# A change to a kernel

A Trainium2 kernel in raw Bass. Each change is traced through the code before it is run; then its result is given, and at the end why.

## The inputs

From the reference program:

~~~python
kernel_name = 'mk_flamingo_gated_d2_seqx_r8_1d5e99'
~~~

The reference program's inputs, by name, type and shape:

~~~text
x: float32 [64, 64, 128]
ctx_1024: float32 [64, 64, 128]
mask_BxS2_bk0: bool [64, 64]
g_xattn: float32 [2]
g_ffn: float32 [2]
L0_xattn_ln_x_g: float32 [128]
L0_xattn_ln_x_b: float32 [128]
L0_xattn_ln_l_g: float32 [128]
L0_xattn_ln_l_b: float32 [128]
L0_xattn_q_gamma: float32 [64]
L0_xattn_k_gamma: float32 [64]
L0_xattn_W_q: float32 [128, 128]
L0_xattn_W_kv: float32 [128, 256]
L0_xattn_W_out: float32 [128, 128]
L0_xattn_b_out: float32 [128]
L0_ffn_norm_g: float32 [128]
L0_ffn_norm_b: float32 [128]
L0_ffn_slot_g: float32 [128]
L0_ffn_slot_b: float32 [128]
L0_ffn_scale: float32 [1]
L0_ffn_slot_embeds: float32 [16, 64, 128]
L0_ffn_Wg: float32 [16, 128, 256]
L0_ffn_bg: float32 [16, 256]
L0_ffn_Wu: float32 [16, 128, 256]
L0_ffn_bu: float32 [16, 256]
L0_ffn_Wd: float32 [16, 256, 128]
L0_ffn_bd: float32 [16, 128]
L1_xattn_gamma_media: float32 [128]
L1_xattn_beta_media: float32 [128]
L1_xattn_gamma_lat: float32 [128]
L1_xattn_beta_lat: float32 [128]
L1_xattn_Wq: float32 [128, 1024]
L1_xattn_bq: float32 [1024]
L1_xattn_Wkv: float32 [128, 2048]
L1_xattn_bkv: float32 [2048]
L1_xattn_Wo: float32 [1024, 128]
L1_xattn_bo: float32 [128]
L1_ffn_router_w: float32 [8, 128]
L1_ffn_w_gate: float32 [8, 256, 128]
L1_ffn_w_up: float32 [8, 256, 128]
L1_ffn_w_down: float32 [8, 128, 256]
~~~

## The kernel

This version passes the check below. Parts that the changes do not touch are left out, as marked.

~~~python
from contextlib import ExitStack
import concourse.bass as bass
from concourse import mybir
F32 = mybir.dt.float32
F32R = mybir.dt.float32r
U8 = mybir.dt.uint8
U32 = mybir.dt.uint32
ALU = mybir.AluOpType
ACT = mybir.ActivationFunctionType
AX = mybir.AxisListType
P = 128
BATCHES = 64
SEQ = 64
D = 128
PAIRS = BATCHES // 2
OB = 8
OP = OB // 2
OT = OB * SEQ
OCTETS = BATCHES // OB
# ... lines 20 to 22 left out
def need(eng, sem, count):
    if isinstance(count, int) and count <= 0:
        return
    eng.wait_ge(sem, count)
# ... lines 27 to 34 left out
def has_core(o):
    return not (isinstance(o, int) and o < 0)
# ... lines 37 to 40 left out
def all_rows(vector):
    return vector.partition_broadcast(P)
def over(ap, n, at):
    ap = ap.unsqueeze(at)
    shape = list(ap.shape)
    shape[at] = n
    return ap.to_broadcast(shape)
class Chip:
    def __init__(self, nc, ins, out, keep):
        self.nc, self.ins, self.out, self.keep = nc, ins, out, keep
        sb = self.sb(keep)
        self.x = sb("x", [P, PAIRS, D])
        self.bn = sb("x_bn", [P, PAIRS, 6])
# ... lines 54 to 60 left out
    def sb(self, ctx):
        def make(name, shape, dt=F32):
            return ctx.enter_context(self.nc.sbuf_tensor(name, shape, dt))
        return make
# ... lines 65 to 83 left out
def stage_start(c):
    nc, ins = c.nc, c.ins
    with ExitStack() as ctx:
        sb, sem = c.sb(ctx), c.sem(ctx)
        graw = sb("gates_raw", [P, 4])
        loaded, gate_loaded = [sem(f"x_loaded{n}") for n in range(4)], sem("gates_loaded")
        zeroed = sem("ident_zeroed")
        block = ctx.enter_context(nc.Block())
        @block.sync
        def _(sp):
# ... lines 94 to 96 left out
            for g in range(4):
                src = ins["g_ffn" if g % 2 else "g_xattn"][g // 2:g // 2 + 1]
                sp.dma_start(graw[:, g:g + 1], src.partition_broadcast(P)).then_inc(gate_loaded, 16)
        @block.gpsimd
        def _(pool):
            pool.memset(c.ident[:], 0.0).then_inc(zeroed, 1)
            pool.wait_ge(zeroed, 1)
# ... lines 104 to 110 left out
        def _(dve):
            for t in range(PAIRS):
                if t % (PAIRS // 4) == 0:
                    dve.wait_ge(loaded[t // (PAIRS // 4)], 16)
                dve.bn_stats(c.bn[:, t, :], c.x[:, t, :])
def stage_attention0(c):
    nc, ins = c.nc, c.ins
    HEADS, DH = 2, 64
    with ExitStack() as ctx:
        sb, sem = c.sb(ctx), c.sem(ctx)
# ... lines 121 to 130 left out
        mask_raw = sb("mask_raw", [1, BATCHES * SEQ], U8)
        bias = sb("mask_bias", [1, BATCHES * SEQ])
        ones = sb("ones_row0", [1, P])
        xh, ch = sb("x_hat0", [P, OP, D]), sb("ctx_hat0", [P, OP, D])
# ... lines 135 to 147 left out
        oT = sb("oT0", [P, OB, SEQ])
        fresh = sb("x_fresh0", [P, OP, D])
        bn = sb("bn_a", [P, OP, 6])
        X, K = c.bank(ctx, "psX", [P, OB, P], 2), c.bank(ctx, "psK", [P, OB // 2, 2 * D], 2)
        S, T = c.bank(ctx, "psS", [P, OB, P], 2), c.bank(ctx, "psT", [P, OB, P], 2)
        names = ("wq_loaded cols_loaded mask_loaded ctx_bn ctx_aggr inv_a inv_b inv_done bias_a "
                 "mask_ready gam_ready gbout_ready zeroed ones_ready x_hat ctx_hat tx kv_in kv_proj kv_copied q_proj "
                 "q_copied squared sum_sq root root_max root_inv kn qn kt qt kT_ready qT_ready sim neg_max shifted "
                 "exped row_sum row_inv probs_normed pt probsT av oT_ready out_proj x_biased x_new bn aggr")
# ... lines 157 to 159 left out
        def half_of(g):
            return slice(g * OB // 2, (g + 1) * OB // 2)
        @block.sync
        def _(sp):
            for n in range(4):
                r = slice(n * PAIRS // 4, (n + 1) * PAIRS // 4)
# ... lines 166 to 168 left out
            for h in range(HEADS):
                r = slice(h * DH, (h + 1) * DH)
                sp.dma_start(gam_raw[r, :], column(ins["L0_xattn_q_gamma"])).then_inc(s["cols_loaded"], 16)
                sp.dma_start(gam[r, 1:2], column(ins["L0_xattn_k_gamma"])).then_inc(s["cols_loaded"], 16)
            sp.dma_start(bout[:], all_rows(ins["L0_xattn_b_out"])).then_inc(s["cols_loaded"], 16)
# ... lines 174 to 179 left out
        def _(pool):
            pool.memset(ones[:], 1.0).then_inc(s["ones_ready"], 1)
            for i in range(2):
                pool.memset(qT[i][:], 0.0).then_inc(s["zeroed"], 1)
# ... lines 184 to 189 left out
            pool.tensor_scalar(bias[:], bias[:], -MASKED, MASKED, ALU.mult, ALU.add).then_inc(s["mask_ready"], 1)
            pool.wait_ge(s["gbout_ready"], 1)
            def body(o, par):
                if has_core(o):
                    for g in range(2):
                        need(pool, s["row_inv"], 2 * o + g + 1)
                        r = half_of(g)
                        pool.tensor_tensor(pr[:, r, :], pr[:, r, :], over(rs[:, r], P, 2), ALU.mult
                                           ).then_inc(s["probs_normed"], 1)
                if has_core(o):
                    need(pool, s["x_hat"], o + 1)
                    xo = c.x[:, bass.ds(4 * o, OP), :]
                    pool.tensor_tensor(xo, xo, over(gbout[:], OP, 1), ALU.add).then_inc(s["x_biased"], 1)
            walk(pool, body)
        @block.vector
        def _(dve):
# ... lines 206 to 219 left out
            def finish(o):
                need(dve, s["out_proj"], o + 1)
                need(dve, s["x_biased"], o + 1)
                xo = c.x[:, bass.ds(4 * o, OP), :]
                dve.scalar_tensor_tensor(fresh[:], T[:, 0:OP, :], c.gates[:, 0:1], xo, ALU.mult, ALU.add
                                         ).then_inc(s["x_new"], 1)
                keep_fresh(c, dve, o, fresh, bn, s["x_new"], s["bn"])
            def body(o, par):
                h = o + 1
                if has_head(o):
                    need(dve, s["tx"], h)
                    for p in range(OP):
                        t = 4 * h + p
                        last = dve.tensor_scalar(xh[:, p, :], c.x[:, t, :], c.stats[:, t, 0:1], c.inv[:, bass.ds(t, 1)],
# ... lines 234 to 240 left out
                if not isinstance(o, int) or o > 0:
                    finish(o - 1)
                if has_core(o):
                    need(dve, s["pt"], o)
                    for g in range(2):
# ... lines 246 to 249 left out
                        dve.tensor_tensor(pr[:, r, :], S[:, r, :], over(nmax[:, r], P, 2), ALU.add
                                          ).then_inc(s["shifted"], 1)
                    for g in range(2):
                        r = half_of(g)
                        need(dve, s["exped"], 2 * o + g + 1)
                        dve.tensor_reduce(rs[:, r], pr[:, r, :], AX.X, ALU.add).then_inc(s["row_sum"], 1)
                        need(dve, s["row_sum"], 2 * o + g + 1)
                        dve.reciprocal(rs[:, r], rs[:, r]).then_inc(s["row_inv"], 1)
                if has_head(o):
                    k = kv[1 - par][:, :, 0:D]
                    parts = [(k[:, half_of(0), :], sq_k[:, half_of(0), :], slice(0, 8)), (q[:], sq_q[:], slice(16, 24)),
                             (k[:, half_of(1), :], sq_k[:, half_of(1), :], slice(8, 16))]
                    for n, (src, square, r) in enumerate(parts):
# ... lines 263 to 269 left out
                        dve.tensor_reduce(ss[:, r], square.rearrange("p b (h d) -> p b h d", h=HEADS), AX.X, ALU.add
# ... lines 271 to 278 left out
                    dve.tensor_tensor(kn[:].rearrange("p b (h d) -> p b h d", h=HEADS),
                                      kv[1 - par][:, :, 0:D].rearrange("p b (h d) -> p b h d", h=HEADS),
                                      over(root[:, 0:16].rearrange("p (b h) -> p b h", h=HEADS), DH, 3), ALU.mult
                                      ).then_inc(s["kn"], 1)
                    dve.tensor_tensor(qn[:].rearrange("p b (h d) -> p (b h) d", h=HEADS),
                                      q[:].rearrange("p b (h d) -> p (b h) d", h=HEADS),
                                      over(root[:, 16:24], DH, 2), ALU.mult).then_inc(s["qn"], 1)
            walk(dve, body)
            finish(OCTETS - 1)
        @block.scalar
        def _(act):
# ... lines 290 to 294 left out
            act.wait_ge(s["zeroed"], 2)
            def body(o, par):
                h = o + 1
                if has_head(o):
# ... lines 299 to 301 left out
                    act.activation(kvin[:, :, SEQ:P], X[:, OP:OB, :].rearrange("p t (b n) -> p (t b) n", b=2),
# ... lines 303 to 305 left out
                    act.activation(kvin[:, :, 0:SEQ], X[:, 0:OP, :].rearrange("p t (b n) -> p (t b) n", b=2),
                                   ACT.Identity, bias=cols[:, 1:2], scale=cols[:, 0:1]).then_inc(s["kv_in"], 1)
                if has_core(o):
# ... lines 309 to 312 left out
                if has_head(o):
# ... lines 314 to 317 left out
                    act.copy(kv[1 - par][:, 0:OB // 2, :], K[:]).then_inc(s["kv_copied"], 1)
# ... lines 319 to 321 left out
                    act.copy(q[:], X[:, 0:OP, :]).then_inc(s["q_copied"], 1)
                if has_head(o):
                    need(act, s["kv_proj"], 2 * h + 2)
                    act.copy(kv[1 - par][:, OB // 2:OB, :], K[:]).then_inc(s["kv_copied"], 1)
                if has_core(o):
                    need(act, s["pt"], o + 1)
                    need(act, s["av"], o)
                    for g in range(2):
                        act.copy(pT[:, half_of(g), :], T[:, half_of(g), :]).then_inc(s["probsT"], 1)
# ... lines 331 to 335 left out
                if has_core(o):
                    need(act, s["av"], o + 1)
                    need(act, s["out_proj"], o)
                    act.copy(oT[0:DH, :, :], S[0:DH, :, 0:SEQ])
                    act.copy(oT[DH:P, :, :], S[DH:P, :, SEQ:P]).then_inc(s["oT_ready"], 1)
                if has_head(o):
# ... lines 342 to 345 left out
                    for hd in range(HEADS):
                        r = slice(hd * DH, (hd + 1) * DH)
                        last = act.activation(
                            qT[1 - par][r, :, hd * SEQ:(hd + 1) * SEQ],
                            K[r, 0:2, :].rearrange("p a (t n) -> p (a t) n", n=SEQ),
# ... lines 351 to 354 left out
        def _(pe):
            pe.wait_ge(s["wq_loaded"], 48)
            def body(o, par):
                h = o + 1
                if has_head(o):
# ... lines 360 to 364 left out
                    for p in range(OP):
                        last = pe.transpose(X[:, OP + p, :], xh[:, p, :], c.ident[:])
                    last.then_inc(s["tx"], 1)
                if has_core(o):
                    need(pe, s["kT_ready"], o + 1)
                    need(pe, s["qT_ready"], o + 1)
                    if isinstance(o, int) and o == 0:
# ... lines 372 to 374 left out
                    for b in range(OB):
                        pe.matmul(S[:, b, :], qT[par][:, b, :], kT[par][:, b, :], start=True, stop=False)
                        last = pe.matmul(S[:, b, 0:SEQ], ones[:], bias[0:1, bass.ds((8 * o + b) * SEQ, SEQ)],
# ... lines 378 to 394 left out
                if has_core(o):
# ... lines 396 to 400 left out
                if has_core(o):
# ... lines 402 to 423 left out
def stage_experts0(c):
    nc, ins = c.nc, c.ins
    E, F = 16, 2 * P
    CH = E // 2
    EH = 2 * E
    LAST = CH * OCTETS - 1
    with ExitStack() as ctx:
        sb, sem = c.sb(ctx), c.sem(ctx)
        wg = [sb(f"w_gate_{n}", [P, E, F], F32R) for n in ("hi", "lo")]
# ... lines 433 to 439 stand in the diff
        slot_gb = sb("slot_gb", [P, 2])
        sst, sinv = sb("slot_stats", [P, CH, 2]), sb("slot_inv", [P, CH])
        xh = sb("x_hat1", [P, OP, D])
        xn = [sb(f"x_normed1_{i}", [P, OP, D]) for i in range(2)]
        lnT = [[sb(f"x_normedT_{n}{i}", [P, OT], F32R) for n in ("hi", "lo")] for i in range(2)]
        ca = [sb(f"combine{i}", [P, OP, E * SEQ]) for i in range(2)]
        na, ra = sb("neg_max_c", [P, OP]), [sb(f"combine_inv{i}", [P, OP]) for i in range(2)]
# ... lines 447 to 453 stand in the diff
        eo = [sb(f"expert_out{i}", [P, OP, D]) for i in range(2)]
        fresh, bn = xh, sb("bn_b", [P, OP, 6])
        G = [c.bank(ctx, f"psG{i}") for i in range(2)]
        U = [c.bank(ctx, f"psU{i}") for i in range(2)]
        OUT, DN = c.bank(ctx, "psOut", [P, OP, D]), c.bank(ctx, "psDown", [P, OP, D])
# ... lines 459 to 465 stand in the diff
                 "combined x_new bn")
        s = {n: sem("b_" + n) for n in names.split()}
        block = ctx.enter_context(nc.Block())
        b_rows = eo[0][0:EH, 0:2, :]
        work = gel[0][:, 0:2 * PAIRS].rearrange("p (a t) -> p a t", a=2)
        sbn = gel[1][:, 0:6 * CH].rearrange("p (t n) -> p t n", n=6)
        se_raw = hid[0][:].rearrange("p a (b d) -> p (a b) d", d=D)
        se_hat = hid[1][:].rearrange("p a (b d) -> p (a b) d", d=D)
        se_T = hid[0][:].rearrange("p a n -> p (a n)")
        wg_raw = ca[0][:].rearrange("p t n -> p (t n)").rearrange("p (e f) -> p e f", e=E)
        wu_raw = ca[1][:].rearrange("p t n -> p (t n)").rearrange("p (e f) -> p e f", e=E)
        def exists(o, ch, ahead):
            return not isinstance(o, int) or 0 <= CH * o + ch + ahead <= LAST
        @block.sync
        def _(sp):
            sp.dma_start(se_raw, ins["L0_ffn_slot_embeds"].rearrange("e s d -> (e s) d")
                         .rearrange("(c p) d -> p c d", p=P)).then_inc(s["slots_loaded"], 16)
            for n, name in enumerate(("slot_g", "slot_b")):
                sp.dma_start(slot_cols[:, n:n + 1], column(ins["L0_ffn_" + name])).then_inc(s["vecs_loaded"], 16)
            sp.dma_start(slot_cols[:, 2:3], all_rows(ins["L0_ffn_scale"])).then_inc(s["vecs_loaded"], 16)
            sp.dma_start(ng[:], all_rows(ins["L0_ffn_norm_g"])).then_inc(s["vecs_loaded"], 16)
            sp.dma_start(nb[:], all_rows(ins["L0_ffn_norm_b"])).then_inc(s["vecs_loaded"], 16)
            for n, name in enumerate(("bg", "bu")):
                sp.dma_start(b_rows[:, n, :], ins["L0_ffn_" + name].rearrange("e (h f) -> (e h) f", h=2)
                             ).then_inc(s["rows_loaded"], 16)
# ... lines 491 to 506 stand in the diff
                    if ch == 0 and has_head(o):
                        need(pool, s["x_hat"], o + 2)
# ... lines 509 to 511 left out
                        pool.tensor_tensor(t[:], xh[:], over(ng[:], OP, 1), ALU.mult).then_inc(s["x_scaled"], 1)
                        need(pool, s["x_scaled"], o + 2)
                        pool.tensor_tensor(t[:], t[:], over(nb[:], OP, 1), ALU.add).then_inc(s["x_normed"], 1)
                    if exists(o, ch, 2):
                        need(pool, s["lb_inv"], k + 3)
                        e = eb[ch % 2]
                        pool.tensor_tensor(e[:], e[:], over(rb[:], SEQ, 2), ALU.mult).then_inc(s["eb_normed"], 1)
            walk(pool, body)
        @block.vector
        def _(dve):
            x_stats(c, dve, s["aggr"])
            dve.wait_ge(s["slots_loaded"], 16)
            for t in range(CH):
                dve.bn_stats(sbn[:, t, :], se_raw[:, t, :]).then_inc(s["slot_bn"], 1)
            for t in range(CH):
                dve.wait_ge(s["slot_bn"], t + 1)
                dve.bn_aggr(sst[:, t, :], sbn[:, t, :]).then_inc(s["slot_aggr"], 1)
            dve.wait_ge(s["slot_aggr"], CH)
# ... lines 530 to 532 left out
            dve.reciprocal(sinv[:], work[:, 1, 0:CH]).then_inc(s["inv_done"], 1)
            dve.wait_ge(s["inv_done"], 2)
            for t in range(CH):
# ... lines 536 to 538 left out
            dve.tensor_copy(bcol[:], DN[:, 0, 0:2 * EH]).then_inc(s["b_ready"], 1)
            dve.wait_ge(s["slot_hi"], 1)
            dve.tensor_tensor(seT[1][:], se_T, seT[0][:].bitcast(F32), ALU.subtract).then_inc(s["slot_lo"], 1)
            dve.wait_ge(s["split_hi"], 1)
            dve.tensor_tensor(wg[1][:], wg_raw, wg[0][:].bitcast(F32), ALU.subtract).then_inc(s["split_lo"], 1)
# ... lines 544 to 561 stand in the diff
                need(dve, s["x_normed"], o + 1)
                for p in range(OP):
                    last = dve.scalar_tensor_tensor(fresh[:, p, :], OUT[:, p, :], ra[par][:, p:p + 1],
                                                    c.x[:, 4 * o + p, :], ALU.mult, ALU.add)
                last.then_inc(s["x_new"], 1)
                keep_fresh(c, dve, o, fresh, bn, s["x_new"], s["bn"])
            def body(o, par):
                for ch in range(CH):
# ... lines 570 to 577 stand in the diff
                        scores = M0.rearrange("p (b n) -> p b n", b=OB)
                        dve.tensor_reduce(nm[:], scores, AX.X, ALU.max, negate=True).then_inc(s["lb_max"], 1)
                        need(dve, s["lb_max"], k + 3)
                        need(dve, s["td"], k + 1)
                        dve.tensor_tensor(e[:], scores, over(nm[:], SEQ, 2), ALU.add).then_inc(s["lb_shifted"], 1)
                    if ch == 0 and has_head(o):
                        need(dve, s["x_normed"], o + 1)
                        for p in range(OP):
                            t = 4 * (o + 1) + p
                            last = dve.tensor_scalar(xh[:, p, :], c.x[:, t, :], c.stats[:, t, 0:1],
                                                     c.inv[:, bass.ds(t, 1)], ALU.subtract, ALU.mult)
# ... lines 589 to 596 stand in the diff
                        need(dve, s["sl_hi"], k + 2)
                        need(dve, s["up"], 4 * k)
                        for b in range(2):
                            hi, lo = (sl[i][n][:].rearrange("p e (t b) n -> p e t b n", b=2)[:, :, :, b, :] for n in (0, 1))
                            last = dve.tensor_tensor(
# ... lines 602 to 608 stand in the diff
                        need(dve, s["lb"], 8 * o)
                        t = lnT[1 - par]
                        dve.tensor_tensor(t[1][:], M0, t[0][:].bitcast(F32), ALU.subtract).then_inc(s["lnT_lo"], 1)
# ... lines 612 to 623 left out
                    if exists(o, ch, 2):
                        e = eb[ch % 2]
                        need(dve, s["lb_exp"], k + 3)
                        need(dve, s["eb_normed"], k + 2)
                        dve.tensor_reduce(rb[:], e[:], AX.X, ALU.add).then_inc(s["lb_sum"], 1)
# ... lines 629 to 634 stand in the diff
            for n, wide in enumerate((PAIRS, CH)):
                act.wait_ge(s["inv_a"], n + 1)
                act.activation(work[:, n, 0:wide], work[:, n, 0:wide], ACT.Sqrt).then_inc(s["inv_b"], 1)
# ... lines 638 to 642 left out
            act.copy(seT[0][:], se_T).then_inc(s["slot_hi"], 1)
            act.wait_ge(s["wg_loaded"], 16)
            act.copy(wg[0][:], wg_raw).then_inc(s["split_hi"], 1)
            act.wait_ge(s["wu_loaded"], 16)
# ... lines 647 to 653 stand in the diff
                need(act, s["hidden"], q - 1)
                act.activation(gel[half][:], G[half][:], ACT.Gelu, bias=bcol[:, 0, 4 * ch + 2 * e + half:][:, 0:1]
                               ).then_inc(s["gelu"], 1)
            def body(o, par):
                for ch in range(CH):
                    k = o * CH + ch
                    i = (ch + 1) % 2
                    if has_core(o):
                        gelu(k, 0, ch, 0)
                        gelu(k, 0, ch, 1)
                    if exists(o, ch, 1):
                        need(act, s["td"], k + 2)
                        need(act, s["sl"], k + 1)
                        act.copy(dn[:], M1).then_inc(s["d_ready"], 1)
                    if has_core(o):
                        gelu(k, 1, ch, 0)
# ... lines 670 to 680 stand in the diff
                        need(act, s["sl"], k + 2)
                        need(act, s["up"], 4 * k)
                        need(act, s["sl_lo"], k)
                        for b in range(2):
                            hi = sl[i][0][:].rearrange("p e (t b) n -> p e t b n", b=2)[:, :, :, b, :]
                            last = act.copy(hi, M[:, b, :].rearrange("p (t e n) -> p e t n", t=OP, e=2))
                        last.then_inc(s["sl_hi"], 1)
                    if ch == 1 and has_head(o):
# ... lines 689 to 691 left out
                        act.copy(lnT[1 - par][0][:], M0).then_inc(s["lnT_hi"], 1)
                    if exists(o, ch, 2):
# ... lines 694 to 704 left out
        def _(pe):
            pe.wait_ge(s["rows_loaded"], 32)
            for n in range(2):
                last = pe.transpose(DN[:, 0, n * EH:(n + 1) * EH], b_rows[:, n, :], c.ident[0:EH, 0:EH])
            last.then_inc(s["b_t"], 1)
            pe.wait_ge(s["slot_hat"], CH)
            for t in range(CH):
                last = pe.transpose(M[:, t // OP, (t % OP) * P:(t % OP + 1) * P], se_hat[:, t, :], c.ident[:])
            last.then_inc(s["slot_tx"], 1)
# ... lines 714 to 720 stand in the diff
                need(pe, s["sl_lo"], k + 1)
                x = [sl[ch % 2][n][:, e, :, :].rearrange("p b n -> p (b n)") for n in (0, 1)]
                cols = slice(half * P, (half + 1) * P)
                need(pe, s["gelu"], q - 1)
# ... lines 725 to 746 stand in the diff
                    k = o * CH + ch
                    i = (ch + 1) % 2
# ... lines 749 to 755 stand in the diff
                        if ch == 2 and has_head(o):
                            need(pe, s["lnT_hi"], o + 2)
                            need(pe, s["lnT_lo"], o + 2)
# ... lines 759 to 761 left out
                        c2 = (ch + 2) % CH
                        ln = lnT[par if ch < CH - 2 else 1 - par]
                        product3(pe, M0, [w[:, c2 * P:(c2 + 1) * P] for w in seT], [w[:] for w in ln]
                                 ).then_inc(s["lb"], 1)
                    if has_core(o):
                        gate_up(k, 0, ch, 1)
                    if exists(o, ch, 1):
# ... lines 769 to 771 left out
                        e = eb[i][:].rearrange("p (t b) n -> p t (b n)", b=2)
                        for t in range(OP):
# ... lines 774 to 779 stand in the diff
                        src = ca[par if ch < CH - 1 else 1 - par]
                        c1 = (ch + 1) % CH
                        if c1 == 0:
                            need(pe, s["la_exp"], 4 * (o + 2))
                        for t in range(OP):
# ... lines 785 to 791 stand in the diff
                        if exists(o, ch, 2):
                            need(pe, s["lb_shifted"], k + 3)
                        src = xn[par if ch < CH - 1 else 1 - par]
                        for b in range(OB):
                            r = slice((b % 2) * SEQ, (b % 2 + 1) * SEQ)
                            last = pe.matmul(M[:, b % 2, (b // 2) * P:(b // 2 + 1) * P], src[r, b // 2, :],
# ... lines 798 to 806 stand in the diff
                        need(pe, s["sl_lo"], k + 2)
                        for t in range(OP):
                            last = pe.transpose(M[:, 0, t * P:(t + 1) * P], xn[1 - par][:, t, :], c.ident[:])
                        last.then_inc(s["tx"], 1)
                    if 2 <= ch < 2 + OP and has_head(o):
# ... lines 812 to 817 left out
                        for half in range(2):
                            last = product3(pe, M[:, half, :], [w[:, p * P:(p + 1) * P] for w in lnT[1 - par]],
# ... lines 820 to 825 stand in the diff
    H = 8
    HP = H // 2
    SCALE = float(D) ** -0.5
    with ExitStack() as ctx:
        sb, sem = c.sb(ctx), c.sem(ctx)
# ... lines 831 to 843 left out
        xh, ch = sb("x_hat2", [P, OP, D]), sb("ctx_hat2", [P, OP, D])
        kvT = [sb(f"kv_inT{i}", [P, OB, P]) for i in range(2)]
        kvN = [sb(f"kv_in2_{i}", [P, OB, D]) for i in range(2)]
        lat = [sb(f"latents_{n}", [P, OB, SEQ], F32R) for n in ("hi", "lo")]
        qT = [sb(f"qAT{i}", [P, OB, H, SEQ]) for i in range(2)]
# ... lines 849 to 852 left out
        fresh, bn = sb("x_fresh2", [P, D]), sb("bn_c", [P, 6])
# ... lines 854 to 858 left out
        names = ("w_loaded o_loaded cols_loaded rows_loaded aggr inv_a inv_b inv_done wt wT_ready bt "
                 "b_ready bv_ready a_prod a_raw a_hi a_lo cq_prod cq_ready b_prod bh_ready bo_prod bo_ready gbo_ready "
                 "x_hat ctx_hat tx kvT lat_hi lat_lo kn kvN q q_ready scores neg_max shifted exped row_sum row_inv normed "
                 "tp probsT av yT out x_biased x_new bn x_kept")
# ... lines 863 to 865 left out
        def exists(o, j, back):
            return not isinstance(o, int) or 0 <= OB * o + j - back < BATCHES
        def q_bank(o, h):
            return Y if not has_core(o) and h % 2 else Q
# ... lines 870 to 879 left out
        def _(sp):
            sp.dma_start(b_rows[:, 0, :], ins["L1_xattn_bq"].rearrange("(h d) -> h d", h=H)).then_inc(s["rows_loaded"], 16)
            sp.dma_start(b_rows[:, 1, :], ins["L1_xattn_bkv"][H * D:2 * H * D].rearrange("(h d) -> h d", h=H)
                         ).then_inc(s["rows_loaded"], 16)
# ... lines 884 to 886 left out
            sp.dma_start(bo[:], all_rows(ins["L1_xattn_bo"])).then_inc(s["o_loaded"], 16)
            for n, name in enumerate(("gamma_media", "beta_media", "gamma_lat", "beta_lat")):
                sp.dma_start(cols[:, n:n + 1], column(ins["L1_xattn_" + name])).then_inc(s["cols_loaded"], 16)
            for n in range(4):
                r = slice(n * PAIRS // 4, (n + 1) * PAIRS // 4)
                sp.dma_start(ctx_sb[:, r, :], tokens(ins["ctx_1024"])[:, r, :]).then_inc(ctx_loaded[n], 16)
        @block.gpsimd
        def _(pool):
            pool.wait_ge(s["b_ready"], 1)
            pool.tensor_copy(bv_all[:], over(b_cols[:, 1, :], P, 2)).then_inc(s["bv_ready"], 1)
# ... lines 897 to 899 left out
            def slot(o, par, j):
                n = o * OB + j
                if exists(o, j, 1):
                    need(pool, s["row_inv"], n)
                    p = pr[(j - 1) % 4]
                    pool.tensor_tensor(p[:], p[:], over(rs[:], P, 2), ALU.mult).then_inc(s["normed"], 1)
                if j == 0 and has_head(o):
                    need(pool, s["x_hat"], o + 2)
                    xo = c.x[:, bass.ds(4 * (o + 1), OP), :]
                    pool.tensor_tensor(xo, xo, over(gbo[:], OP, 1), ALU.add).then_inc(s["x_biased"], 1)
                if j == 1 and has_head(o):
# ... lines 911 to 913 left out
                    pool.tensor_tensor(lat[1][:], kvT[1 - par][:, :, SEQ:P], lat[0][:].bitcast(F32), ALU.subtract
# ... lines 915 to 917 left out
        def _(dve):
# ... lines 919 to 923 left out
            def hats(h):
                need(dve, s["tx"], h)
                for p in range(OP):
                    t = OP * h + p
                    last = dve.tensor_scalar(xh[:, p, :], c.x[:, t, :], c.stats[:, t, 0:1],
# ... lines 929 to 953 left out
            dve.tensor_tensor(bo[:], O[:, 0:D], bo[:], ALU.add).then_inc(s["bo_ready"], 1)
            def slot(o, par, j):
                n = o * OB + j
                if j == 0 and has_head(o) and has_core(o):
                    hats(o + 1)
                if exists(o, j, 0):
# ... lines 960 to 963 left out
                    dve.tensor_tensor(pr[j % 4][:], S[j % 2][:], over(nmax[j % 2][:], P, 2), ALU.add).then_inc(s["shifted"], 1)
                if exists(o, j, 1):
                    need(dve, s["exped"], n)
                    need(dve, s["normed"], n - 1)
                    dve.tensor_reduce(rs[:], pr[(j - 1) % 4][:], AX.X, ALU.add).then_inc(s["row_sum"], 1)
                    need(dve, s["row_sum"], n)
                    dve.reciprocal(rs[:], rs[:]).then_inc(s["row_inv"], 1)
                if j % 2 == 1 and exists(o, j, 5):
# ... lines 972 to 975 left out
                    dve.scalar_tensor_tensor(fresh[:], O[:, 0:D], c.gates[:, 2:3], c.x[:, t, :], ALU.mult, ALU.add
                                             ).then_inc(s["x_new"], 1)
                    need(dve, s["x_new"], t + 1)
                    dve.bn_stats(bn[:], fresh[:]).then_inc(s["bn"], 1)
                    dve.tensor_scalar(c.x[:, t, :], fresh[:], 1.0, None, ALU.mult)
                    need(dve, s["bn"], t + 1)
                    dve.tensor_scalar(c.bn[:, t, :], bn[:], 1.0, None, ALU.mult).then_inc(s["x_kept"], 1)
            slots(dve, slot)
        @block.scalar
        def _(act):
# ... lines 986 to 988 left out
            act.copy(a[0][:], a_raw[:]).then_inc(s["a_hi"], 1)
# ... lines 990 to 997 left out
            def slot(o, par, j):
# ... lines 999 to 1001 left out
                if exists(o, j, 0):
                    need(act, s["shifted"], n + 1)
                    act.activation(pr[j % 4][:], pr[j % 4][:], ACT.Exp).then_inc(s["exped"], 1)
                if exists(o, j, 2):
                    need(act, s["tp"], n - 1)
                    need(act, s["av"], n - 3)
                    act.copy(pT[j % 2][:], T[:].rearrange("p a b -> p (a b)")).then_inc(s["probsT"], 1)
                if 2 <= j <= 5 and has_head(o):
                    q_out(o, par, 2 * (j - 2) + 1)
                if exists(o, j, 3):
# ... lines 1012 to 1014 left out
                    act.copy(yT[(m // 2) % 2][:, :, (m % 2) * SEQ:(m % 2 + 1) * SEQ],
                             Y[:].rearrange("p (h n) -> p h n", h=H)).then_inc(s["yT"], 1)
                if j == 0 and has_head(o):
                    need(act, s["tx"], o + 2)
                    need(act, s["scores"], 8 * o)
                    act.activation(kvT[1 - par][:, :, SEQ:P], X[:, OP:OB, :].rearrange("p t (b n) -> p (t b) n", b=2),
                                   ACT.Identity, bias=cols[:, 3:4], scale=cols[:, 2:3]).then_inc(s["kvT"], 1)
                    act.activation(kvT[1 - par][:, :, 0:SEQ], X[:, 0:OP, :].rearrange("p t (b n) -> p (t b) n", b=2),
# ... lines 1023 to 1026 left out
                if j == 2 and has_head(o):
                    need(act, s["kn"], o + 2)
                    need(act, s["av"], 8 * o)
                    act.copy(kvN[1 - par][:], X[:]).then_inc(s["kvN"], 1)
            slots(act, slot)
        @block.tensor
        def _(pe):
            pe.wait_ge(s["rows_loaded"], 32)
# ... lines 1035 to 1064 left out
            def q_in(o, par, h):
                Q = q_bank(o, h)
                need(pe, s["lat_lo"], o + 2)
                need(pe, s["q_ready"], 8 * (o + 1) + h - (not has_core(o)))
                product3(pe, Q[:], [w[:, h, :] for w in a], [w[:].rearrange("p b n -> p (b n)") for w in lat]
                         ).then_inc(s["q"], 1)
            def slot(o, par, j):
                n = o * OB + j
                if exists(o, j, 0):
# ... lines 1074 to 1083 left out
                if j % 2 == 1 and exists(o, j, 5):
# ... lines 1085 to 1091 left out
                if exists(o, j, 2):
# ... lines 1093 to 1099 left out
                if exists(o, j, 3):
# ... lines 1101 to 1105 left out
                if j == 0 and has_head(o):
# ... lines 1107 to 1111 left out
                    for p in range(OP):
                        last = pe.transpose(X[:, OP + p, :], xh[:, p, :], c.ident[:])
# ... lines 1114 to 1121 left out
def stage_experts1(c):
    nc, ins = c.nc, c.ins
    E, HALVES = 8, 2
    WB = E * HALVES // OP
    TAKEN = -3e38
    with ExitStack() as ctx:
        sb, sem = c.sb(ctx), c.sem(ctx)
        raw = [sb(f"w_{n}_raw1", [P, E * HALVES, P]) for n in ("gate", "up", "down")]
        wgu = [[sb(f"w_{n}T_{m}1", [P, E * HALVES, P], F32R) for m in ("hi", "lo")] for n in ("gate", "up")]
        wd = sb("w_downT1", [P, E * HALVES, D])
# ... lines 1132 to 1134 left out
        xh = [sb(f"x_hat3_{i}", [P, OP, D]) for i in range(2)]
# ... lines 1136 to 1140 left out
        top, first = sb("top", [P, 2, PAIRS]), sb("first", [P, PAIRS])
# ... lines 1142 to 1144 left out
        hid = [sb(f"hidden3_{i}", [P, HALVES, OT]) for i in range(2)]
# ... lines 1146 to 1152 left out
        names = ("router_loaded order_ready aggr inv_a inv_b inv_done rt r_hi r_lo wt w_hi w_lo wd_ready x_hat tx "
                 "ln_hi ln_lo lT lT_copied logits copied route ratio cw_ready gate up silu hidden down added")
# ... lines 1155 to 1180 left out
        def _(dve):
# ... lines 1182 to 1214 left out
            for k in range(2):
                dve.tensor_reduce(top[:, k, :], logits[:], AX.X, ALU.max).then_inc(s["route"], 1)
                dve.wait_ge(s["route"], route + 1)
                dve.tensor_tensor(eq[:], logits[:], over(top[:, k, :], E, 2), ALU.is_equal).then_inc(s["route"], 1)
                dve.wait_ge(s["route"], route + 2)
                dve.tensor_tensor(eq[:], eq[:], over(order[:], PAIRS, 1), ALU.mult).then_inc(s["route"], 1)
                dve.wait_ge(s["route"], route + 3)
                dve.tensor_reduce(first[:], eq[:], AX.X, ALU.max).then_inc(s["route"], 1)
                dve.wait_ge(s["route"], route + 4)
                dve.tensor_tensor(taken[k][:], eq[:], over(first[:], E, 2), ALU.is_equal).then_inc(s["route"], 1)
# ... lines 1225 to 1233 left out
            dve.tensor_scalar(share[:, 0, :], ratio[:], 1.0, None, ALU.add).then_inc(s["route"], 1)
# ... lines 1235 to 1245 left out
            dve.tensor_tensor(cw[:], taken[0][:], taken[1][:], ALU.add).then_inc(s["cw_ready"], 1)
            dve.wait_ge(s["cw_ready"], 1)
            def add(o, e):
# ... lines 1249 to 1255 left out
            def body(o):
                for e in range(E):
                    q = 2 * (E * o + e)
                    for half in range(HALVES):
# ... lines 1260 to 1262 left out
                        dve.tensor_tensor(hid[e % 2][:, half, :], U[half][:], act_[half][:], ALU.mult
                                          ).then_inc(s["hidden"], 1)
# ... lines 1265 to 1271 left out
        def _(act):
# ... lines 1273 to 1275 left out
            act.copy(rw[0][:], Y[1][:, 0, 0:E]).then_inc(s["r_hi"], 1)
            def logits_out(o):
                act.wait_ge(s["lT"], o + 1)
                need(act, s["logits"], o - 1)
                act.copy(logitsT[o % 2][:], LT).then_inc(s["lT_copied"], 1)
            for o in range(OCTETS):
                act.wait_ge(s["tx"], o + 1)
                act.copy(lnT[0][:, o, :], TX[o % 2][:]).then_inc(s["ln_hi"], 1)
                if o > 0:
                    logits_out(o - 1)
            for k in range(3 * WB):
# ... lines 1287 to 1291 left out
                if k < 2 * WB:
                    act.copy(wgu[k // WB][0][:, r, :], src).then_inc(s["w_hi"], 1)
                else:
                    act.copy(wd[:, r, :], src).then_inc(s["wd_ready"], 1)
            act.wait_ge(s["route"], 12)
            act.activation(ratio[:], ratio[:], ACT.Exp).then_inc(s["ratio"], 1)
            def body(o):
                for e in range(E):
                    q = 2 * (E * o + e)
                    for half in range(HALVES):
                        need(act, s["gate"], q + half + 1)
                        need(act, s["hidden"], q + half - 1)
                        act.activation(act_[half][:], G[half][:], ACT.Silu).then_inc(s["silu"], 1)
            octets(act, body)
        @block.tensor
        def _(pe):
# ... lines 1308 to 1349 left out
            def down(o, e):
                q = E * o + e
                need(pe, s["hidden"], 2 * (q + 1))
                if isinstance(o, int) and q < 2:
                    pe.wait_ge(s["copied"], 1)
                need(pe, s["added"], q - 1)
                for t in range(OP):
                    for half in range(HALVES):
                        last = pe.matmul(Y[e % 2][:, t, :], hid[e % 2][:, half, t * P:(t + 1) * P],
                                         wd[:, HALVES * e + half, :], start=(half == 0), stop=(half == 1))
                last.then_inc(s["down"], 1)
# ... lines 1361 to 1377 left out
def keep_fresh(c, dve, o, fresh, bn, made, bn_done):
    need(dve, made, o + 1)
    for p in range(OP):
        dve.bn_stats(bn[:, p, :], fresh[:, p, :]).then_inc(bn_done, 1)
# ... lines 1382 to 1384 left out
def x_stats(c, dve, done):
    for t in range(PAIRS):
        dve.bn_aggr(c.stats[:, t, :], c.bn[:, t, :]).then_inc(done, 1)
    dve.wait_ge(done, PAIRS)
def norm_scales(dve, work, sources, done):
    for n, (stats, twice) in enumerate(sources):
        a, b = (1.0 + EPS, EPS * EPS) if twice else (1.0, EPS)
        dve.tensor_scalar(work[:, n, 0:stats.shape[1]], stats[:, :, 1], a, b, ALU.mult, ALU.add).then_inc(done, 1)
def program(nc, ins, out, stages=(stage_start, stage_attention0, stage_experts0, stage_attention1, stage_experts1)):
# ... lines 1394 to 1402 left out
    arrays, ins = {}, {}
# ... lines 1404 to 1406 left out
        ins[name] = nc.dram_tensor(f"in_{name}", a.shape, mybir.dt.from_np(a.dtype), kind="ExternalInput").ap()
# ... lines 1408 to 1411 left out
~~~

## The check

Each version is built for the chip and then run in the instruction-level simulator with its race detector on. The run must end, and the outputs must be finite and agree with the reference within bounds. A version can fail by a data race, a semaphore race, a deadlock, NaN or inf, wrong values, a read of memory that it has not written, or a refusal by the build. The simulator fills memory that was never written with NaN and refuses most reads of bytes that still belong to an earlier tile.

## Change 1, to the kernel above

~~~diff
--- before.py
+++ after.py
@@ -433,7 +433,7 @@
         wu = [sb(f"w_up_{n}", [P, E, F], F32R) for n in ("hi", "lo")]
         wd = sb("w_down", [P, E, 2, D])
         seT = [sb(f"slotsT_{n}", [P, E * SEQ], F32R) for n in ("hi", "lo")]
-        bd = sb("b_down", [P, E, D])
+        bd = sb("b_down", [P, CH, D])
         bcol = sb("b_cols", [P, 2, EH])
         ng, nb = sb("norm_g", [P, D]), sb("norm_b", [P, D])
         slot_cols = sb("slot_cols", [P, 3])
@@ -447,7 +447,7 @@
         eb = [sb(f"dispatchT{i}", [P, OB, SEQ]) for i in range(2)]
         nm, rb = sb("neg_max_d", [P, OB]), sb("dispatch_inv", [P, OB])
         dn = sb("dispatch", [P, OP, P])
-        ct = [[sb(f"combineT{i}{e}", [P, OP, P]) for e in range(2)] for i in range(2)]
+        ct = [sb(f"combineT{i}", [P, OP, P]) for i in range(2)]
         sl = [[sb(f"slots_{n}{i}", [P, 2, OB, SEQ], F32R) for n in ("hi", "lo")] for i in range(2)]
         gel = [sb(f"gelu{i}", [P, OT]) for i in range(2)]
         hid = [sb(f"hidden{i}", [P, 2, OT]) for i in range(2)]
@@ -459,7 +459,7 @@
         M = c.bank(ctx, "psM", [P, 2, 512], 2)
         M0 = M[:, 0, :]
         M1 = M[:, 1, :].rearrange("p (t s) -> p t s", t=OP)
-        names = ("wg_loaded wu_loaded wd_loaded slots_loaded vecs_loaded rows_loaded split_hi split_lo zeroed "
+        names = ("wg_loaded wu_loaded wd_loaded slots_loaded vecs_loaded rows_loaded split_hi split_lo "
                  "aggr inv_a inv_b inv_done slot_bn slot_aggr slot_gb slot_hat slot_tx slot_T slot_hi slot_lo b_t b_ready "
                  "x_hat x_scaled x_normed tx lnT_hi lnT_lo la la_max la_exp la_inv la_gated lb lb_max lb_shifted lb_exp "
                  "lb_sum lb_inv eb_normed td d_ready ct_t ct_ready sl sl_hi sl_lo gate up gelu hidden down eo_ready "
@@ -491,16 +491,15 @@
             sp.dma_start(wg_raw, ins["L0_ffn_Wg"].rearrange("e d f -> d e f")).then_inc(s["wg_loaded"], 16)
             sp.dma_start(wu_raw, ins["L0_ffn_Wu"].rearrange("e d f -> d e f")).then_inc(s["wu_loaded"], 16)
             sp.dma_start(wd[:], ins["L0_ffn_Wd"].rearrange("e (h f) o -> f e h o", h=2)).then_inc(s["wd_loaded"], 16)
-            sp.dma_start(bd[:].rearrange("p e d -> p (e d)"),
-                         all_rows(ins["L0_ffn_bd"].rearrange("e d -> (e d)"))).then_inc(s["wd_loaded"], 16)
+            for e in range(2):
+                sp.dma_start(bd[e * SEQ:(e + 1) * SEQ, :, :],
+                             ins["L0_ffn_bd"].rearrange("(c e) d -> e c d", e=2)[e].partition_broadcast(SEQ)
+                             ).then_inc(s["wd_loaded"], 16)
         @block.gpsimd
         def _(pool):
             pool.wait_ge(s["vecs_loaded"], 16 * 5)
             pool.tensor_scalar(slot_gb[:], slot_cols[:, 0:2], slot_cols[:, 2:3], None, ALU.mult
                                ).then_inc(s["slot_gb"], 1)
-            for i in range(2):
-                for e in range(2):
-                    pool.memset(ct[i][e][:], 0.0).then_inc(s["zeroed"], 1)
             def body(o, par):
                 for ch in range(CH):
                     k = o * CH + ch
@@ -544,18 +543,18 @@
             dve.wait_ge(s["split_hi"], 2)
             dve.tensor_tensor(wu[1][:], wu_raw, wu[0][:].bitcast(F32), ALU.subtract).then_inc(s["split_lo"], 1)
             dve.wait_ge(s["split_lo"], 2)
-            dve.wait_ge(s["wd_loaded"], 32)
+            dve.wait_ge(s["wd_loaded"], 48)
             def hidden(k, e, ch, half):
                 q = 4 * k + 2 * e + half
                 need(dve, s["up"], q + 1)
                 need(dve, s["gelu"], q + 1)
-                need(dve, s["down"], 2 * k + e - 1)
+                need(dve, s["down"], 2 * k)
                 dve.scalar_tensor_tensor(hid[e][:, half, :], U[half][:], bcol[:, 1, 4 * ch + 2 * e + half:][:, 0:1],
                                          gel[half][:], ALU.add, ALU.mult).then_inc(s["hidden"], 1)
-            def expert_out(k, e, ch):
-                need(dve, s["down"], 2 * k + e + 1)
-                need(dve, s["combined"], 2 * k + e - 1)
-                dve.tensor_tensor(eo[e][:], DN[:], over(bd[:, 2 * ch + e, :], OP, 1), ALU.add
+            def expert_out(k, g, ch):
+                need(dve, s["down"], 2 * k + g + 1)
+                need(dve, s["combined"], 2 * k + g - 1)
+                dve.tensor_tensor(eo[g][:], DN[:], over(bd[:, ch, :], OP, 1), ALU.add
                                   ).then_inc(s["eo_ready"], 1)
             def finish(o, par):
                 need(dve, s["combined"], 2 * CH * (o + 1))
@@ -570,8 +569,8 @@
                     k = o * CH + ch
                     if has_core(o):
                         hidden(k, 0, ch, 0)
-                        if ch == 0 and not (isinstance(o, int) and o == 0):
-                            finish(o - 1, 1 - par)
+                        if exists(o, ch, -1):
+                            expert_out(k - 1, 1, (ch - 1) % CH)
                     if exists(o, ch, 2):
                         e = eb[ch % 2]
                         need(dve, s["lb"], k + 3)
@@ -589,8 +588,9 @@
                         last.then_inc(s["x_hat"], 1)
                     if has_core(o):
                         hidden(k, 0, ch, 1)
+                        if ch == 0 and not (isinstance(o, int) and o == 0):
+                            finish(o - 1, 1 - par)
                         hidden(k, 1, ch, 0)
-                        expert_out(k, 0, ch)
                         hidden(k, 1, ch, 1)
                     if exists(o, ch, 1):
                         i = (ch + 1) % 2
@@ -602,7 +602,7 @@
                                 lo, M[:, b, :].rearrange("p (t e n) -> p e t n", t=OP, e=2), hi.bitcast(F32), ALU.subtract)
                         last.then_inc(s["sl_lo"], 1)
                     if has_core(o):
-                        expert_out(k, 1, ch)
+                        expert_out(k, 0, ch)
                     if ch == 1 and has_head(o):
                         need(dve, s["lnT_hi"], o + 2)
                         need(dve, s["la"], 4 * o)
@@ -629,6 +629,7 @@
                         need(dve, s["lb_sum"], k + 3)
                         dve.reciprocal(rb[:], rb[:]).then_inc(s["lb_inv"], 1)
             walk(dve, body)
+            expert_out(LAST, 1, CH - 1)
             finish(OCTETS - 1, 1)
         @block.scalar
         def _(act):
@@ -647,7 +648,6 @@
             act.copy(wu[0][:], wu_raw).then_inc(s["split_hi"], 1)
             act.wait_ge(s["b_ready"], 1)
             act.wait_ge(s["split_lo"], 2)
-            act.wait_ge(s["zeroed"], 4)
             def gelu(k, e, ch, half):
                 q = 4 * k + 2 * e + half
                 need(act, s["gate"], q + 1)
@@ -670,11 +670,7 @@
                     if exists(o, ch, 1):
                         need(act, s["ct_t"], k + 2)
                         need(act, s["combined"], 2 * k)
-                        for e in range(2):
-                            for b in range(2):
-                                last = act.copy(ct[i][e][b * SEQ:(b + 1) * SEQ, :, b * SEQ:(b + 1) * SEQ],
-                                                M1[e * SEQ:(e + 1) * SEQ, :, b * SEQ:(b + 1) * SEQ])
-                        last.then_inc(s["ct_ready"], 1)
+                        act.copy(ct[i][:], M1).then_inc(s["ct_ready"], 1)
                     if has_core(o):
                         gelu(k, 1, ch, 1)
                     if exists(o, ch, 1):
@@ -714,7 +710,7 @@
             pe.wait_ge(s["slot_lo"], 1)
             pe.wait_ge(s["b_ready"], 1)
             pe.wait_ge(s["split_lo"], 2)
-            pe.wait_ge(s["wd_loaded"], 32)
+            pe.wait_ge(s["wd_loaded"], 48)
             def gate_up(k, e, ch, half):
                 q = 4 * k + 2 * e + half
                 need(pe, s["sl_hi"], k + 1)
@@ -725,22 +721,27 @@
                 product3(pe, G[half][:], [w[:, 2 * ch + e, cols] for w in wg], x).then_inc(s["gate"], 1)
                 need(pe, s["hidden"], q - 1)
                 product3(pe, U[half][:], [w[:, 2 * ch + e, cols] for w in wu], x).then_inc(s["up"], 1)
-            def down(k, e, ch):
-                need(pe, s["hidden"], 4 * k + 2 * e + 2)
-                need(pe, s["eo_ready"], 2 * k + e)
-                for t in range(OP):
+            def down(k, g, ch):
+                need(pe, s["hidden"], 4 * k + 4)
+                need(pe, s["eo_ready"], 2 * k + g)
+                for j in range(OP):
+                    b = OP * g + j
                     for half in range(2):
-                        last = pe.matmul(DN[:, t, :], hid[e][:, half, t * P:(t + 1) * P], wd[:, 2 * ch + e, half, :],
-                                         start=(half == 0), stop=(half == 1))
+                        for e in range(2):
+                            last = pe.matmul(DN[e * SEQ:(e + 1) * SEQ, j, :], hid[e][:, half, b * SEQ:(b + 1) * SEQ],
+                                             wd[:, 2 * ch + e, half, :], start=(half == 0), stop=(half == 1))
                 last.then_inc(s["down"], 1)
-            def combine(k, e, ch, o=None):
-                need(pe, s["eo_ready"], 2 * k + e + 1)
-                first = ch == 0 and e == 0
+            def combine(k, g, ch, o=None):
+                need(pe, s["eo_ready"], 2 * k + g + 1)
+                if g == 0:
+                    need(pe, s["ct_ready"], k + 1)
+                first = ch == 0 and g == 0
                 if first:
                     need(pe, s["x_new"], o)
-                for t in range(OP):
-                    last = pe.matmul(OUT[:, t, :], ct[ch % 2][e][:, t, :], eo[e][:, t, :], start=first and t == 0,
-                                     stop=(ch == CH - 1 and e == 1), skip_group_check=True)
+                for j in range(OP):
+                    t, r = 2 * g + j // 2, slice(j % 2 * SEQ, (j % 2 + 1) * SEQ)
+                    last = pe.matmul(OUT[r, t, :], ct[ch % 2][:, t, r], eo[g][:, j, :], start=first and j < 2,
+                                     stop=(ch == CH - 1), skip_group_check=True)
                 last.then_inc(s["combined"], 1)
             def body(o, par):
                 for ch in range(CH):
@@ -749,7 +750,8 @@
                     if has_core(o):
                         gate_up(k, 0, ch, 0)
                         if exists(o, ch, -1):
-                            combine(k - 1, 1, (ch - 1) % CH)
+                            down(k - 1, 1, (ch - 1) % CH)
+                            combine(k - 1, 0, (ch - 1) % CH, o)
                     if exists(o, ch, 2):
                         need(pe, s["sl_hi"], k + 1)
                         need(pe, s["sl_lo"], k + 1)
@@ -774,6 +776,8 @@
                             last = pe.transpose(M1[:, t, :], e[:, t, :], c.ident[:])
                         last.then_inc(s["td"], 1)
                     if has_core(o):
+                        if exists(o, ch, -1):
+                            combine(k - 1, 1, (ch - 1) % CH)
                         gate_up(k, 1, ch, 0)
                     if exists(o, ch, 1):
                         need(pe, s["d_ready"], k + 2)
@@ -785,7 +789,6 @@
                             last = pe.transpose(M1[:, t, :], src[:, t, c1 * P:(c1 + 1) * P], c.ident[:])
                         last.then_inc(s["ct_t"], 1)
                     if has_core(o):
-                        down(k, 0, ch)
                         gate_up(k, 1, ch, 1)
                     if exists(o, ch, 1):
                         need(pe, s["ct_ready"], k + 2)
@@ -798,9 +801,7 @@
                                              dn[r, b // 2, :], start=True, stop=True)
                         last.then_inc(s["sl"], 1)
                     if has_core(o):
-                        need(pe, s["ct_ready"], k + 1)
-                        combine(k, 0, ch, o)
-                        down(k, 1, ch)
+                        down(k, 0, ch)
                     if ch == 1 and has_head(o):
                         need(pe, s["x_normed"], o + 2)
                         need(pe, s["sl_hi"], k + 2)
@@ -820,6 +821,8 @@
                                             [w[:, half * 512:(half + 1) * 512] for w in seT])
                         last.then_inc(s["la"], 1)
             walk(pe, body)
+            down(LAST, 1, CH - 1)
+            combine(LAST, 0, CH - 1)
             combine(LAST, 1, CH - 1)
 def stage_attention1(c):
     nc, ins = c.nc, c.ins
~~~

### Trace

1. The diff, hunk by hunk.
 - `bd` shrinks from `[P, E, D]` to `[P, CH, D]`; `ct` goes from four tiles to two.
 - The semaphore name `zeroed` leaves this stage, along with the four Pool memsets and ACT's `wait_ge(s["zeroed"], 4)`.
 - `bd` is loaded by two DMAs; the `wd_loaded` waits become 48 on DVE and PE.
 - `hidden` waits `down` at 2k; `expert_out` is indexed by g with bias `bd[:, ch, :]`.
 - DVE order: `expert_out(k-1, 1)` moves into the next chunk, `finish(o - 1)` moves below the x_hat block and `hidden(k,0,ch,1)`, and `expert_out(k,0)` moves below the sl_lo block.
 - ACT: four block copies into `ct` become one copy.
 - PE: `down` and `combine` are rewritten on half-partition outputs of DN and OUT; their places in the body and the tail change.

2. bd and its count. wd gives 16 and the two bd DMAs give 32, so 48 matches both waits. The view `"(c e) d -> e c d"` indexed at e is [8, 128], broadcast to 64 rows, so partition e*64+s holds `bd[2c+e]`. DN rows will be (e s), so `bd[:, ch, :]` is the right bias for both experts.

3. Removed `zeroed`. Its only visible wait in this stage, on ACT, goes with it. Does any unwritten part of `ct` get read? `act.copy(ct[i][:], M1)` writes all 128 partitions × 4 × 128, and `combine` waits `ct_ready` k+1 at g == 0. Closed.

4. Index meaning. M1 is the transpose of `src[:, t, c1*P:...]`, so ct is [(e s), t, (b n)]. `sl` has batch index 2t+b, so `hid[e][:, half, b*64:(b+1)*64]` with b = 4g+j is one batch. Combine uses t = 2g + j//2 and rows (j%2)*64. For g=1, j=3: b=7, t=3, rows 64:128. Correct. Contracting over all 128 (e s) rows sums both experts, which replaces two block-diagonal products.

5. PSUM bits in DN. For each j the order is half 0 e 0 (start, partitions 0-63), half 0 e 1 (start, partitions 64-127), then half 1 of each. Does the second start wipe the first group? The Trainium skill's page on PSUM says `first_mm` clears the bank only over the 32-partition quadrants written, so quadrants 0-1 and 2-3 are independent. The next j clears bits only after the previous j has finished its sum, and data stays. Outputs start at 0 or 64, legal column positions with 64 stationary columns.

6. PSUM bits in OUT. At ch 0, g 0, start is set for j=0 (rows 0:64) and j=1 (rows 64:128), both t=0. Together they clear all four quadrants of the bank. j=2 and 3 and all of g=1 find clear bits and overwrite; later chunks add. Closed.

7. hid, DN, eo and ct reuse.
 - `hidden(k,...)` waits `down` at 2k, which `down(k-1,1)` produces. PE runs that after `gate_up(k,0,ch,0)`; it waits `hidden` 4k and `eo_ready` 2k-1, both from the previous chunk. No cycle.
 - `expert_out(k,g)` waits `combined` 2k+g-1, exactly `combine(k-1,g)`, the last reader of `eo[g]`.
 - `down(k,g)` waits `eo_ready` 2k+g, so DN has been read.
 - ACT's ct copy waits `combined` 2k, meaning `combine(k-1,1)`, which PE now issues before the transposes giving `ct_t`. No cycle.
 - Tail, k = 63: DVE runs `expert_out(63,1)`; PE runs `down(63,1)`, `combine(63,0)`, `combine(63,1)`; `combined` reaches 128 = 2*8*8, what `finish(7)` needs.

8. OUT reuse. `combine(8o, 0, 0, o)` is issued at ch 1 and waits `x_new` at o, given by `finish(o-1)`. `finish(o-1)` at ch 0 waits `combined` 16o, reached by `combine(8o-1, 1)`, before `gate_up(k,1,0)`. That combine needs `eo_ready` 16o, from `expert_out(8o-1,1)`, which DVE issues before finish. No deadlock.

9. The moved `finish`. `fresh, bn = xh, sb("bn_b", [P, OP, 6])` makes fresh the x_hat tile. With the new order at ch 0, DVE runs the block `if ch == 0 and has_head(o)`, which writes `xh`, then `hidden(k,0,ch,1)`, then `finish(o - 1, 1 - par)`, which writes `fresh[:, p, :]`, the same bytes. Who reads xh in between? Pool: `need(pool, s["x_hat"], o + 2)` followed by `pool.tensor_tensor(t[:], xh[:], ...)` giving `x_scaled`, then `x_normed`.

10. Counts for o = 1. body(-1), body(0), body(1) write x_hat numbers 1, 2, 3. In body(1) the DVE block waits `x_normed` 2 and writes number 3; Pool then reads it, ending at `x_normed` 3. `finish(0)` waits `need(dve, s["x_normed"], o + 1)`, that is 1, already met. Its other wait is `combined` 16.

11. Can `combined` 16 carry Pool's third read? PE's wait on `x_normed` o+2 = 3 stands under `if ch == 1 and has_head(o)` or later, after combine(7,1), which is issued at ch 0. PE's td step at ch 0 transposes chunk k+1, whose `eb_normed` (number k+2) Pool made one chunk earlier, ahead of this xh read; even number k+3 would be produced later, in ch 0. `hidden(8,0,0,1)` waits on up, gelu and down, none fed by this read. The lines left out before the PE td step would have to wait on a later Pool result to change this, yet the printed indexing needs none.

12. Why the earlier place was ordered: before the x_hat block, `finish(0)` overwrote number 2, whose `x_normed` 2 PE had awaited at ch 1 of body(0), before many combines counted in 16. The weak constant 1 was harmless there. After the move that chain covers only number 2, while number 3 is the content overwritten. Pool and DVE are independent engines and the Trainium skill's overview warns that unsynchronised access to one memory is a hazard.

13. Remaining: the DVE writes of xh among themselves share a queue, and the bn waits inside keep_fresh are unchanged. The overwrite could also damage normalised tokens if Pool is slow, but the missing order exists on every schedule.

14. Weighing: the index, bit, count and deadlock checks hold. The one fault is Pool's read of `xh` against DVE's write of `fresh` in `finish(0)` within body(1), unordered. The forecast is a data race reported on `x_hat1`. A smaller doubt is a check on the two interleaved DN groups, but they occupy separate quadrants.

Verdict before the run: it fails with a data race (chance of passing: 6 in 100).

### Result

The version failed with a data race.

~~~text
RaceCondition: Single-core race (core 0)
WRITE(x_hat1) without proper synchronization with prior op WRITE(x_hat1) which is DVE instruction #592, but this WRITE is only synchronized with DVE instructions through #590.
Prior Instruction I-2260 : DVE TensorScalarPtr out=[dt.float32@x_hat1_set:[[512, 128], [1, 128]]] in=[dt.float32@x_set:R[DVE_tmp_2267][[4096, 128], [1, 128]], dt.float32@x_stats_set:R[DVE_tmp_2273][[64, 128], [1, 1]], dt.float32@x_inv_set:R[DVE_tmp_2277][[32, 128], [1, 1]]] op0=AluOpType.subtract reverse0=False op1=AluOpType.mult reverse1=False apply_transpose=False is_tensor_scalar_addr=False is_scalar_tensor_tensor=False is_tensor_tensor_scan=False negate_second_output=False 
Current Instruction I-2346 : DVE TensorScalarPtr out=[dt.float32@x_hat1_set:[[512, 128], [1, 128]]] in=[dt.float32@psOut_set:[[512, 128], [1, 128]], dt.float32@combine_inv0_set:[[4, 128], [1, 1]], dt.float32@x_set:R[DVE_tmp_2353][[4096, 128], [1, 128]]] op0=AluOpType.mult reverse0=False op1=AluOpType.add reverse1=False apply_transpose=False is_tensor_scalar_addr=False is_scalar_tensor_tensor=True is_tensor_tensor_scan=False negate_second_output=False 
~~~

## Trying a fix

Steps 9 to 12 found it. The message's prior write I-2260, DVE #592, is the `xh` block; the current write I-2346, synchronized through #590, is `finish`'s write to `fresh`. A wait for `x_normed` at `o + 2` before `finish` orders both that write and Pool's read.

~~~diff
--- before.py
+++ after.py
@@ -590,4 +590,6 @@
                         hidden(k, 0, ch, 1)
                         if ch == 0 and not (isinstance(o, int) and o == 0):
+                            if has_head(o):
+                                need(dve, s["x_normed"], o + 2)
                             finish(o - 1, 1 - par)
                         hidden(k, 1, ch, 0)
~~~

`x_normed` number `o + 2` follows Pool's read of `xh`, which follows `x_hat` number `o + 2`, so both accesses precede the overwrite. `has_head(o)` keeps the last octet from waiting for a ninth count. The new risk is a deadlock, if Pool's left-out waits before that read need DVE work placed after `finish`; likely they need only earlier readers of `xn`. Another fault hidden by the first remains possible, but the other counts hold. Chance of passing: 88 in 100.

The patched version passed the check.

The pass confirms that the added wait closes the reported pair and brings no deadlock here; the patched version was not run on a chip. It cures the fault. `x_normed` at `o + 2` also waits for Pool's add of `nb`, which does not touch `xh`; `x_scaled` at the same count should do. Steps 9 to 12 had named Pool's read, not the write pair. The deadlock risk was a guess at left-out lines.

## Why change 1 failed

The rule is that engines are ordered only by semaphores, from the Trainium skill's architecture page; that the DVE pair itself needs a wait is the message's. Before the change `finish` stood ahead of the block that writes `xh`, so it overwrote the older contents, which a chain through PE had already covered.

On a chip harm is likely, not run: Pool's multiply of `xh` may read the residual result in place of the normalised tokens.

The trace in hindsight. The forecast was right. Steps 9 and 10 decided it: the alias, and a wait of 1 against a needed 3. The pair reported differs from the one forecast: DVE write against DVE write, not Pool's read.

Step 13 is false in what it dismisses: "the DVE writes of xh among themselves share a queue" is so, but it closes the very pair that the message reports; the checker wants a semaphore wait there. Step 14's "The one fault" is therefore also false, since it leaves this pair out.

Step 11 allowed for left-out PE lines. The patched version keeps the two interleaved `DN` groups and passes, so that doubt of step 14 is settled for this check.

To carry over. When a block that writes a tile is reordered against another writer of an aliased tile, list the aliases and recount the later writer's waits, with what they carry through other engines, against the newest write and its readers, same-engine writes included.
